# A change to a kernel

A Trainium2 kernel in Tile. Each change is traced through the code before it is run; then its result is given, and at the end why.

## The kernel

This version passes the check below. Parts that the changes do not touch are left out, as marked.

~~~python
from contextlib import ExitStack, nullcontext
import concourse.bass as bass
import concourse.tile as tile
from concourse import bass_isa, mybir
from concourse._compat import with_exitstack
from concourse.masks import make_identity
F32 = mybir.dt.float32
F32R = mybir.dt.float32r
BF16 = mybir.dt.bfloat16
U8 = mybir.dt.uint8
AF = mybir.ActivationFunctionType
ALU = mybir.AluOpType
AX = mybir.AxisListType
PSUM = bass.MemoryType.PSUM
P = 128
BN_EPS = 1e-6
LN_EPS = 1e-5
NEG_BIG = -9000000000000000.0
TINY = 1e-30
(G_ENC, B_ENC, MB_ENC, MG_ENC, MBETA_ENC, MB_DEC, MG_DEC, MBETA_DEC, Q_B, K_B) = range(10)
NPRM = 10
@with_exitstack
# ... lines 23 to 47 left out
):
    nc = tc.nc
    N, F = x.shape
    H = w0.shape[1]
    C = F // P
    NT = (N + P - 1) // P
    NFULL = N // P
    BLOCKS = [(i * P, min(P, N - i * P)) for i in range(NT)]
    BANK = 512
    Q = 32
    REST = N - NFULL * P
    assert 0 < REST <= Q and C * Q == P
    const = ctx.enter_context(tc.tile_pool(name="const", bufs=1))
    big = ctx.enter_context(tc.tile_pool(name="big", bufs=1))
    small = ctx.enter_context(tc.tile_pool(name="small", bufs=4))
    ident = const.tile([P, P], F32, name="ident")
    make_identity(nc, ident)
    prm_sb = const.tile([P, NPRM, C], F32, name="prm_sb")
    rdeg = const.tile([P, NT], F32, name="rdeg")
    ones = const.tile([P, P], F32, name="ones")
    nc.vector.memset(ones, 1.0)
    quarters = const.tile([P, C, Q], F32, name="quarters")
# ... lines 70 to 78 left out
    def rows_tile(name):
        return big.tile([P, NT, F], F32, tag="rows", name=name)
    def load_weight(pool, w, name):
        t = pool.tile([P, C, F], F32, tag=name, name=name)
        nc.sync.dma_start(t, w.rearrange("(c p) o -> p c o", p=P))
        return t
    def load_row(pool, v, name):
        t = pool.tile([P, F], F32, tag=name, name=name)
        nc.sync.dma_start(t, v.partition_broadcast(P))
        return t
    def inv_std(dst, var, eps):
        nc.vector.tensor_scalar(dst, var, eps, None, ALU.add)
        nc.scalar.activation(dst, dst, AF.Sqrt)
        nc.vector.reciprocal(dst, dst)
    def row_stats(y, n):
        st = small.tile([P, 6], F32, tag="ln_st", name="ln_st")
        nc.vector.bn_stats(st[:n], y)
        mv = small.tile([P, 2], F32, tag="ln_mv", name="ln_mv")
        nc.vector.bn_aggr(mv[:n], st[:n])
        rstd = small.tile([P, 1], F32, tag="ln_rstd", name="ln_rstd")
        inv_std(rstd[:n], mv[:n, 1:2], LN_EPS)
        return mv[:n, 0:1], rstd[:n]
    def layer_norm(dst, y, n):
        mean, rstd = row_stats(y, n)
        nc.vector.tensor_scalar(dst, y, mean, rstd, ALU.subtract, ALU.mult)
    def project_rows(ps, xt, w, n):
        for c in range(C):
            nc.tensor.matmul(ps[:n], xt[:, c, :n], w[:, c, :], start=(c == 0), stop=(c == C - 1))
    NHALF, HB, HP = 2, 3, 2
    HW = 2 * ((N + 3) // 4)
    assert HW <= HB * BANK and NT * P - N < P and NT % 2 == 0
    HSPAN = [(k * HW, min(HW, N - k * HW)) for k in range(NHALF)]
    BW = 2 * ((HW + 2 * HB - 1) // (2 * HB))
    HCH = [[(q * BW, min(BW, w - q * BW)) for q in range(HB)] for _, w in HSPAN]
    CHUNKS = [(h0 + q0, w) for (h0, _), ch in zip(HSPAN, HCH) for q0, w in ch]
    NCH = len(CHUNKS)
    PIECES = [(0, P), (P, CHUNKS[0][1] - P)] + CHUNKS[1:]
    SQ = 4
    SW = 2 * ((HW + 2 * SQ - 1) // (2 * SQ))
    SCH = [[(q * SW, min(SW, w - q * SW)) for q in range(SQ)] for _, w in HSPAN]
    BIG, GUARD = 1.0e30, 1.0 + 2.0**-21
    ORDER = list(range(NT // 2)) + [NT - 1] + list(range(NT // 2, NT - 1))
    ALONE, LAST = 3, 2
    assert ORDER.index(NT - 1) % 2 == ALONE % 2 == NT % 2 + 1
    KEPT = [(8, 11, 14, 18), (1, 4, 7, 9, 11, 14, 17, 20)]
    KEPT = [[ORDER[k] for k in places] for places in KEPT]
    zeros = const.tile([P, NT, NHALF], F32, name="zeros")
    nc.vector.memset(zeros, 0.0)
    dram = ctx.enter_context(tc.tile_pool(name="dram", bufs=1, space=bass.MemoryType.DRAM))
    adj_d = dram.tile([N, N], F32, name="adj_d")
    mqk_d = dram.tile([C, P, C, P], F32, name="mqk_d")
    wqT_d = dram.tile([P, C, P], F32, name="wqT_d")
    wkT_d = dram.tile([P, C, F], F32, name="wkT_d")
    qscale = float(1.0 / F**0.5)
    uq = const.tile([P, C], F32, name="uq")
    feats = ExitStack()
    pf = feats.enter_context(tc.tile_pool(name="feat", bufs=1, side="right"))
    with ExitStack() as l0:
        p0 = l0.enter_context(tc.tile_pool(name="l0", bufs=1))
        kept_d = {
            (hf, p, jt): dram.tile([P, HP, HW], F32, name=f"kept_{hf}_{p}_{jt}")
# ... lines 140 to 144 left out
        f1_d = dram.tile([H, N], F32, name="f1_d")
        SR = SQ * SW // 17
        assert SR <= P and SR * 17 == SQ * SW
        sum_d = dram.tile([H, NHALF, SQ, SW], F32, name="sum_d")
        rs_d = dram.tile([H, NHALF, SQ, SW], F32, name="rs_d")
        def feat_tile(name):
            return pf.tile([P, C, N], F32, tag="feat", name=name)
        ones32 = p0.tile([P, 32], F32, name="ones32")
        nc.vector.memset(ones32, 1.0)
        f2h = p0.tile([P, NT, H], F32, name="f2h")
        nc.vector.memset(f2h[:, NT - 1, :], 0.0)
        HR = (HB - 1) * Q + REST
        def copies(rows):
            for r in range(1, HB):
                nc.gpsimd.dma_start(rows[r * Q : r * Q + REST], rows[:REST])
        bm1 = p0.tile([P, C], F32, name="bm1")
        w0T_sb = p0.tile([P, H, P], F32, name="w0T_sb")
        xw = rows_tile("xw")
        xT_sb = feat_tile("xT_sb")
        def load_mlp(w, name):
            t = pf.tile([P, C, F], F32, tag="mlp_w", name=name)
            nc.sync.dma_start(t, w.rearrange("(c p) o -> p c o", p=P))
            return t
        def project(att, psum):
            held = pf.tile([P, C, F], F32, tag="mlp_w", name="held").rearrange("p c f -> p (c f)")
            w0x = held[:, : H * (P + 2)].rearrange("p (h e) -> p h e", h=H)
            v12 = att.tile([P, H, 2], F32, tag="v12", name="v12", bufs=1)
# ... lines 172 to 175 left out
            for ci, (c0, w) in enumerate(CHUNKS):
# ... lines 177 to 182 left out
                if HB <= ci and len(blocks) < 2:
                    j0 = P * len(blocks)
                    a = att.tile([P, HW], F32, tag="a", name="a", bufs=4)
# ... lines 186 to 188 left out
            pv = psum.tile([P, H, 2], F32, tag="psm0", name="pv")
# ... lines 190 to 196 left out
            stage, *f1b = [
                att.tile([P, HW], F32, tag="f1b", name=name, bufs=HP + 1)
                for name in ["f1_rows"] + ["f1b"] * HP
            ]
            def f1_rows(ci, dst):
                c0, w = CHUNKS[ci]
                pf = psum.tile([P, BANK], F32, tag=f"psm{ci % 2}", name="pf")
                for h in range(H):
                    nc.tensor.matmul(
                        pf[32 * h : 32 * h + 32, :w],
                        wv1[:, h, :],
                        xT_sb[:, h, c0 : c0 + w],
                        start=True,
                        stop=True,
                    )
                nc.vector.tensor_copy(dst[:, :w], pf[:, :w])
# ... lines 213 to 220 left out
            def values_of(jt):
                j0, n = BLOCKS[jt]
                pxw = psum.tile([P, H // HP, BANK], F32, tag=f"po{jt % HB}", name="pxw")
# ... lines 224 to 244 left out
            AT_ONCE = NT - 5
            for jt in range(AT_ONCE):
                values_of(jt)
            def rest(step):
                with tc.issue_after(step.ins):
                    for jt in range(AT_ONCE, NT):
                        values_of(jt)
                    for ci in range(HB, NCH):
                        c0, w = CHUNKS[ci]
                        f1c = att.tile([P, BW], F32, tag="rs", name="f1c")
                        f1_rows(ci, f1c)
                        nc.gpsimd.dma_start(f1_d[:, c0 : c0 + w], f1c[0 : 32 * H : 32, :w])
                    copies(xw[:, NT - 1, :])
                    copies(f2h[:, NT - 1, :])
                    nc.vector.tensor_scalar(bm1, prm_sb[:, MB_DEC, :], 1.0, None, ALU.subtract)
            return f1b, blocks, spread, rest
        def spread_sums(att, hf, p):
            w = HSPAN[hf][1]
            t = att.tile([P, HP, HW], F32, tag="rb", name="rb", bufs=1)
# ... lines 264 to 275 left out
        def attention_pass(values, first, att, psum, finish, f1b=None, blocks=(), spread=None, rest=None, taken={}):
            def count(hf, jt, att, a=None):
                h0, w = HSPAN[hf]
                j0, n = BLOCKS[jt]
                if a is None:
                    a = att.tile([P, HW], F32, tag="a", name="a", bufs=3)
                    nc.sync.dma_start(a[:n, :w], adj_d[j0 : j0 + n, h0 : h0 + w])
                z = att.tile([P, HW], U8, tag="z", name="z", bufs=1)
# ... lines 284 to 292 left out
            def form(hf, p, jt, att, prepare, f1b, tv):
# ... lines 294 to 298 left out
                else:
                    a = att.tile([P, HW], F32, tag="a", name="a", bufs=4 if first else 3)
# ... lines 301 to 316 left out
                if prepare:
                    z = att.tile([P, HW], F32, tag="z", name="z", bufs=1)
# ... lines 319 to 346 left out
            def sum_tiles():
                return [
                    psum.tile([P, BANK], F32, tag=f"psm{k}", name="psm", bufs=1) for k in range(HP)
                ]
# ... lines 351 to 354 left out
            for hf, (h0, w) in enumerate(HSPAN):
                for p in range(H // HP):
                    prepare = first and p == 0
                    if f1b is None or not prepare or hf > 0:
# ... lines 359 to 362 left out
                        if first:
                            f1b = [
                                att.tile([P, HW], F32, tag="f1b", name="f1b", bufs=HP + 1)
# ... lines 366 to 370 left out
                        else:
                            both = att.tile([P, HP, HW], F32, tag="f1b", name="f1b", bufs=2)
# ... lines 373 to 380 left out
                    for place, jt in enumerate(ORDER):
# ... lines 382 to 384 left out
                        t = att.tile([P, HP, HW], F32, tag="t", name="t", bufs=4)
# ... lines 386 to 404 left out
                        if po is None:
                            both = [
                                psum.tile([P, HP, BANK], F32, tag=f"po{q}", name="po", bufs=1)
# ... lines 408 to 434 left out
                        else:
                            whole, m = [], P
                            for k, tag in enumerate(("z", "pair")):
                                both = att.tile([P, HW], F32, tag=tag, name="pair", bufs=1)
# ... lines 439 to 457 left out
        def elu(pool, ps, w, bias=None, less=-1.0, dst=None, last=False):
            r = pool.tile([P, BW], F32, tag="elu_r", name="elu_r", bufs=4)[:, :w]
            m = pool.tile([P, BW], F32, tag="elu_m", name="elu_m", bufs=2)[:, :w]
# ... lines 461 to 464 left out
            if last:
                ready = small.tile([P, 1], F32, tag="ready", name="ready")
# ... lines 467 to 471 left out
        def stats_tile(name, k):
            return p0.tile([P, C, k, 6], F32, tag=name, name=name)
        def batch_scale(stats, gamma, name, more=0):
            mv = pf.tile([P, C, 2], F32, name=f"{name}_mv")
            for c in range(C):
                k = stats.shape[2] - (more if c + 1 < C else 0)
                nc.vector.bn_aggr(mv[:, c, :], stats[:, c, :k].rearrange("p k s -> p (k s)"))
            scale = pf.tile([P, C], F32, name=f"{name}_scale")
            inv_std(scale, mv[:, :, 1], BN_EPS)
            nc.vector.tensor_tensor(scale, scale, prm_sb[:, gamma, :], ALU.mult)
            return scale, mv[:, :, 0]
        ready = [None]
        def batch_shift(scale, mean, beta, name):
            shift = pf.tile([P, C], F32, name=f"{name}_shift")
            nc.vector.tensor_tensor(shift, mean, scale, ALU.mult)
            ready[0] = nc.vector.tensor_tensor(shift, prm_sb[:, beta, :], shift, ALU.subtract)
            return shift
# ... lines 489 to 504 left out
        bias = p0.tile([P, 2, C], F32, name="enc_bias")
        with (
            tc.tile_pool(name="att_a", bufs=2) as att,
            tc.tile_pool(name="ps_a", bufs=1, space=PSUM) as psum,
        ):
# ... lines 510 to 513 left out
            def keep(hf, p, po, sums):
# ... lines 515 to 524 left out
                sm = [att.tile([P, BW], F32, tag="rs", name="sm") for _ in range(HP)]
                if not final:
# ... lines 527 to 533 left out
                    few = att.tile([SR, HP, 17], F32, tag="few", name="few", bufs=1)
# ... lines 535 to 540 left out
                    def scaled(k, r, counted):
                        h = HP * p + k
                        q0, qw = SCH[hf][r]
                        dst = ft[:, h, h0 + q0 : h0 + q0 + qw]
                        if not counted:
                            nc.vector.tensor_tensor(dst, dst, rb[:, k, q0 : q0 + qw], ALU.mult)
                        else:
                            nc.vector.bn_stats(stats[:, h, SQ * hf + r, :], dst)
# ... lines 549 to 554 left out
                sel = att.tile([P, HW], F32, tag="a", name="sel", bufs=4)
# ... lines 556 to 560 left out
                for k in range(HP):
# ... lines 562 to 565 left out
                    for r, (q0, qw) in enumerate(SCH[hf]):
                        pb = psum.tile(
# ... lines 568 to 587 left out
            for name, w in (("wq", wq), ("wk", wk)):
                for part in range(2):
                    tag = "z" if len(raws) == 3 else "a"
                    t = att.tile([P, HW], F32, tag=tag, name=name, bufs=1 if tag == "z" else 4)
# ... lines 592 to 599 left out
            for k, wt in enumerate((wqT, wkT)):
                for o in range(C):
                    slot = o % 2
                    tp = psum.tile([P, BANK], F32, tag=f"psm{slot}", name="tp_w", bufs=1)
# ... lines 604 to 611 left out
        with (
            tc.tile_pool(name="att_c", bufs=1) as att,
            tc.tile_pool(name="ps_c", bufs=1, space=PSUM) as psum,
        ):
            mqk = emb[:, NT - 3 * C : NT - 2 * C, :]
            def merged(c):
                ps = psum.tile([P, F], F32, tag="misc", name="ps_m", bufs=2)
                for o in range(C):
                    nc.tensor.matmul(
                        ps,
                        wqT[:, o, c * P : (c + 1) * P],
                        wkT[:, o, :],
                        start=(o == 0),
                        stop=(o == C - 1),
                    )
                nc.scalar.activation(mqk[:, c, :], ps, AF.Copy, scale=qscale)
# ... lines 628 to 630 left out
            pm = small_product(
                psum.tile([P, F], F32, tag="misc", name="ps_shift", bufs=2),
# ... lines 633 to 656 left out
            pu = small_product(
                psum.tile([P, F], F32, tag="misc", name="ps_u", bufs=2),
# ... lines 659 to 664 left out
            for ci, (c0, w) in enumerate(CHUNKS):
                pss = []
                for o in range(C):
                    if o % HP == 0:
                        slot = (C * ci + o) // HP % HB
                        pair = psum.tile([P, HP, BANK], F32, tag=f"po{slot}", name="ps_mlp")
# ... lines 671 to 689 left out
                while turned < NT and sum(BLOCKS[turned]) <= c0 + w:
                    j0, n = BLOCKS[turned]
                    tp = psum.tile([P, C, P], F32, tag="misc", name="tp_emb", bufs=2)
# ... lines 693 to 726 left out
            def load_x(x_held, ci):
                c0, w = PIECES[ci]
                nc.sync.dma_start(
                    x_held[ci], xT[:, c0 : c0 + w].rearrange("(c p) j -> p c j", p=P)
                )
            def decode(hf, p, po, rb):
                h0, w = HSPAN[hf]
                if p == 0:
                    linked = att.tile([P, HW], BF16, tag="linked", name="linked")
# ... lines 736 to 743 left out
                def take(k, q):
                    h = HP * p + k
                    q0, qw = HCH[hf][q]
                    nc.vector.scalar_tensor_tensor(
                        t[:, h, q0 : q0 + qw],
                        po[HB * k + q][:, :qw],
                        scale2[:, h : h + 1],
                        rb[:, k, q0 : q0 + qw],
                        ALU.mult,
                        ALU.mult,
                    )
                def shifted(k, q):
                    h = HP * p + k
                    q0, qw = HCH[hf][q]
                    y = t[:, h, q0 : q0 + qw]
                    nc.vector.scalar_tensor_tensor(
                        y, y, shift2[:, h : h + 1], linked[:, q0 : q0 + qw], ALU.add, ALU.mult
                    )
                def turn(k, q):
                    h = HP * p + k
                    q0, qw = HCH[hf][q]
                    y = t[:, h, q0 : q0 + qw]
                    ps = po[HB * k + q]
                    if not final:
                        ps = psum.tile([P, BANK], F32, tag="misc", name="ps_y", bufs=2)
                    nc.tensor.matmul(ps[:, :qw], w0T_sb[:, h, :], y, start=True, stop=True)
                    elu(att, ps[:, :qw], qw, dst=y)
                def mlp(q, o, st, wide, part=None):
# ... lines 772 to 776 left out
                    ps = psum.tile([P, BANK], F32, tag="misc", name="ps_dec", bufs=2)
# ... lines 778 to 786 left out
                    if wide:
                        if o == 0:
                            st["r"] = att.tile([P, HP, HW], F32, tag="t", name="r_dec", bufs=4)
# ... lines 790 to 801 left out
                    def add(dst, y, r, o, nth):
                        nc.vector.tensor_tensor(dst, y, r, ALU.add)
                        nc.vector.bn_stats(stats[:, o, nth, :], dst)
# ... lines 805 to 816 left out
                def after(k, q):
                    shifted(k, q)
                    turn(k, q)
# ... lines 820 to 832 left out
                def begin(q):
                    for k in range(HP):
                        take(k, q)
                    for k in range(HP):
                        shifted(k, q)
                def turns(q):
                    for k in range(HP):
                        turn(k, q)
# ... lines 841 to 863 left out
                rest = [
                    att.tile([P, HP, HW], F32, tag="t", name=name, bufs=4).rearrange(
# ... lines 866 to 872 left out
                w1_sb = pf.tile([P, C, F], F32, tag="mlp_w", name="w1_sb")
# ... lines 874 to 893 left out
        dsum = small.tile([P, NT], F32, tag="dsum", name="dsum")
# ... lines 895 to 900 left out
    with (
        tc.tile_pool(name="l1", bufs=1) as p1,
        tc.tile_pool(name="l1ps", bufs=2, space=PSUM) as psum,
        ExitStack() as main,
    ):
        hid_hi = p1.tile([P, NT, F], F32R, name="hid_hi")
        hid_lo = p1.tile([P, NT, F], F32R, name="hid_lo")
        nc.gpsimd.memset(hid_hi[:, NT - 1, :].bitcast(F32), 0.0)
        work = main.enter_context(tc.tile_pool(name="l1w", bufs=2))
        with tc.tile_pool(name="l1a", bufs=1) as pre:
# ... lines 911 to 914 left out
            for ci, (c0, w) in enumerate(PIECES):
# ... lines 916 to 925 left out
                while turned < NT and sum(BLOCKS[turned]) <= c0 + w:
                    it = turned
                    i0, n = BLOCKS[it]
                    tp = psum.tile([P, C, P], F32, tag="po0", name="tp_out")
                    for c in range(C):
                        nc.tensor.transpose(tp[:n, c, :], ot[:, c, i0 : i0 + n], ident)
                    ps = psum.tile([P, F], F32, tag="po1", name="ps_hid")
# ... lines 933 to 935 left out
                    less = small.tile([P, 1], F32, tag="less", name="less")
                    nc.vector.tensor_scalar(less[:n], mean, rstd, -1.0, ALU.mult, ALU.mult)
                    nc.scalar.activation(xs[:n, it, :], rows, AF.Identity, bias=less[:n], scale=rstd)
                    full = pre.tile([P, F], F32, tag="full", name="full")
# ... lines 940 to 953 left out
        pw2 = l2_weights.enter_context(tc.tile_pool(name="l2wt", bufs=1, side="right"))
        G = 4
        later = []
        for g in range(0, NT, G):
# ... lines 958 to 965 left out
            pos = {
                it: psum.tile([P, F], F32, tag=f"po{it - g}", name="ps_nb", bufs=1 + (it - g < 2))
                for it in group
            }
            for jt, (j0, m) in enumerate(BLOCKS):
# ... lines 971 to 973 left out
                raw = work.tile([P, G * P], F32, tag="raw", name="raw", bufs=5)
                a = work.tile([P, G * P], F32R, tag="at", name="at", bufs=3)
# ... lines 976 to 1003 left out
    featp = ctx.enter_context(tc.tile_pool(name="featp", bufs=1))
    GROUP = 2
    HF = F // 2
    assert NT % GROUP == 0 and NFULL == NT - 1 and HF == 2 * P
    GROUPS = [[g, g + 1] for g in range(0, NT, GROUP)]
    NG = len(GROUPS)
    REMNANT = NG - 1
    GSPAN = [(g[0] * P, sum(BLOCKS[it][1] for it in g)) for g in GROUPS]
    GW = GROUP * P
    x2_d = dram.tile([N, F], F32, name="x2_d")
    x3_d = dram.tile([N, F], F32, name="x3_d")
    v3_d = dram.tile([N, F], F32, name="v3_d")
    def key_tile(name):
        t = featp.tile([P, C, NFULL * P + Q], F32, tag="keys", name=name)
        nc.vector.memset(t[:, :, N:], 0.0)
        return t
    def transpose_rows(psum, dst, rows, n, copy):
        tp = psum.tile([P, C, P], F32, tag="tp", name="tp")
        for c in range(C):
            nc.tensor.transpose(tp[:, c, :n], rows[:n, c * P : (c + 1) * P], ident[:n, :n])
        copy(dst, tp[:, :, :n])
    def project_wide(psum, w, xt, width, put):
        for o in range(C):
            ps = psum.tile([P, BANK], F32, tag="tp", name="ps_wide")
            for c in range(C):
                nc.tensor.matmul(
                    ps[:, :width],
                    w(c, o),
                    xt(c),
                    start=(c == 0),
                    stop=(c == C - 1),
                )
            put(o, ps[:, :width])
    def softmax_layer(att, psum, later, keys, vals, query, score, weigh, load_rest, finish, mirror):
        full, S, apart, vals4, po = vals
        def key_order(gi):
            half = NG // 2 + 1
            late = list(range(half)) + [REMNANT] + list(range(half, REMNANT))
            if not mirror:
                return late if gi else list(range(NG))
            early = [g for g in late if g < gi]
            late = [g for g in late if g >= gi]
            place = {g: (k + 0.5) / len(early) for k, g in enumerate(early)}
            place |= {g: (k + 0.5) / len(late) for k, g in enumerate(late)}
            order = sorted(place, key=place.get)
            assert order[0] != REMNANT
            return order
        kept = {
            (g, gi): dram.tile([GSPAN[gi][1], GW], F32, name=f"scores_{g}_{gi}")
# ... lines 1053 to 1055 left out
        def rows_of(g, dst, src):
            if g != REMNANT:
                return [(dst, src.rearrange("(b p) i -> p b i", p=P))]
            return [(dst[:, 0, :], src[:P]), (dst[:REST, 1, :], src[P:])]
        def load_a(gi, g):
            c0, w = GSPAN[gi]
            j0, m = GSPAN[g]
            a = att.tile([P, GROUP, GW], F32, tag="a", name="a_cols", bufs=4)
            src = adjT[j0 : j0 + m, c0 : c0 + w]
            if g != REMNANT:
                nc.sync.dma_start(a[:, :, :w], src.rearrange("(b p) i -> p b i", p=P))
                return a
            nc.vector.memset(a[:, 1, :], 0.0)
            nc.sync.dma_start(a[:, 0, :w], src[:P])
            for r in range(0, P, Q):
                nc.sync.dma_start(a[r : r + REST, 1, :w], src[P:])
            return a
        def one_score(st, k):
# ... lines 1074 to 1077 left out
            ps = psum.tile([P, GROUP, GW], F32, tag="ps_s", name="ps_s")
            e = att.tile([P, GROUP, GW], F32, tag="e", name="e", bufs=LAG + 2)
            sizes = [BLOCKS[it][1] for it in GROUPS[gi]]
            if mirror and g < gi:
                s = att.tile([P, GROUP, GW], F32, tag="q", name="s_kept", bufs=2)
# ... lines 1083 to 1091 left out
            else:
                own = mirror and g == gi
                for jb, jt in enumerate(GROUPS[g]):
                    j = BLOCKS[jt][0]
                    if jt == NT - 1:
                        parts = psum.tile([P, BANK], F32, tag="tp", name="ps_parts")
# ... lines 1098 to 1119 left out
                    if own and jb == 0 and g != REMNANT:
                        s = att.tile([P, GROUP, GW], F32, tag="x", name="s_own", bufs=4)
# ... lines 1122 to 1124 left out
            if mirror and g > gi:
                s = att.tile([P, GROUP, GW], F32, tag="x", name="s_raw", bufs=4)
# ... lines 1127 to 1131 left out
            if k == 1:
                st["mx"] = att.tile([P, GROUP, GW], F32, tag="mx", name="mx", bufs=1)
# ... lines 1134 to 1138 left out
        def in_pairs(g, w, do, *tiles):
            if g != REMNANT:
                do([t[:, :, :w] for t in tiles])
            else:
                do([t[:, 0, :w] for t in tiles])
                do([t[:REST, 1, :w] for t in tiles])
        def largest(st):
# ... lines 1146 to 1149 left out
            tp = psum.tile([P, C, P], F32, tag="tp", name="tp_mx")
            nm = small.tile([P, GROUP], F32, tag="nm", name="nm")
            dg = att.tile([P, GROUP, P], F32, tag="dg", name="dg", bufs=1)
# ... lines 1153 to 1168 left out
        def spread(st):
            gi, dg = st["gi"], st["dg"]
            w = GSPAN[gi][1]
            pb = psum.tile([P, BANK], F32, tag="tp", name="pb")
# ... lines 1173 to 1182 left out
            st["nmax"] = att.tile([P, GW], F32, tag="nmax", name="nmax", bufs=2)
            nc.scalar.copy(st["nmax"][:, :w], pb[:, :w])
        def begin_exp(st, k):
            w = GSPAN[st["gi"]][1]
            e = st["e"][k][:, :, :w]
            nm = st["nmax"][:, :w].unsqueeze(1).to_broadcast([P, GROUP, w])
            nc.vector.tensor_tensor(e, e, nm, ALU.add)
            nc.scalar.activation(e, e, AF.Exp)
        def end_exp(st, k):
# ... lines 1192 to 1194 left out
            if k == 0:
                st["acc"] = att.tile([P, GROUP, GW], F32, tag="acc", name="acc", bufs=1)
                nc.vector.tensor_copy(st["acc"][:, :, :w], e[:, :, :w])
            else:
                acc = st["acc"]
                in_pairs(g, w, lambda p: nc.vector.tensor_tensor(*p, ALU.add), acc, acc, e)
            if weigh:
                weigh(e[:, :, :w], load_a(gi, g)[:, :, :w])
            if g != REMNANT:
                t = att.tile([P, 2 * GROUP, P], F32, tag="T", name="T", bufs=2)
                if gi == REMNANT:
                    d = t.rearrange("p q i -> p (q i)")[:, :w]
                    nc.vector.tensor_tensor(d, e[:, 1, :w], e[:, 0, :w], ALU.subtract)
# ... lines 1208 to 1213 left out
                st.setdefault("t", {})[k] = t
            if k == NG - 1:
                row_sums(st)
        def row_sums(st):
            gi = st["gi"]
            pr = psum.tile([P, BANK], F32, tag="tp", name="pr")
            rs = small.tile([P, GROUP], F32, tag="rs", name="rs")
            for b, it in enumerate(GROUPS[gi]):
                n = BLOCKS[it][1]
                for jb in range(GROUP):
                    nc.tensor.matmul(
                        pr[:n, b : b + 1],
                        st["acc"][:, jb, b * P : b * P + n],
                        ones[:, 0:1],
                        start=(jb == 0),
                        stop=(jb == GROUP - 1),
                    )
                nc.vector.reciprocal(rs[:n, b : b + 1], pr[:n, b : b + 1])
            st["rs"] = rs
        def one_sum(st, k):
            gi, g = st["gi"], st["order"][k]
            w = GSPAN[gi][1]
            e = st["e"][k]
            last = k == NG - 1
            def product(bank, half, lhsT, rhs, rows=slice(0, P), first=None):
                nc.tensor.matmul(
                    po[bank][rows, half, :],
                    lhsT,
                    rhs,
                    start=(k == 0 and half == 0) if first is None else first,
                    stop=last,
                    skip_group_check=True,
                )
            if gi == REMNANT:
                i = [slice(0, P), slice(w - Q, w)]
                if g != REMNANT:
                    d = st["t"].pop(k).rearrange("p q i -> p (q i)")
                    v0, v1 = full[:, GROUP * g, :], full[:, GROUP * g + 1, :]
                    terms = [
                        (0, e[:, 0], v0[:, :HF]),
                        (0, e[:, 1], v1[:, :HF]),
                        (1, e[:, 0], S[:, g, 0, :]),
                        (1, d, v1[:, HF:]),
                    ]
                    for n, (half, x, v) in enumerate(terms):
                        product(0, half, x[:, i[0]], v, first=(k == 0 and n == 0))
                    for n, (half, x, v) in enumerate(terms):
                        product(
                            1, 0, x[:, i[1]], v, rows=slice(n * Q, (n + 1) * Q), first=(k == 0)
                        )
                else:
                    for jb, n in ((0, P), (1, REST)):
# ... lines 1266 to 1270 left out
                        for half in range(2):
                            quarter = 2 * half + jb
                            product(
                                1, 0, e[:n, jb, i[1]],
                                full[:n, NT - 2 + jb, half * HF : (half + 1) * HF],
                                rows=slice(quarter * Q, (quarter + 1) * Q),
                            )
                return
            i1, i2 = slice(0, P), slice(P, GW)
            if g == REMNANT:
                v = full[:, NT - 2, :]
                product(0, 1, e[:, 0, i1], v[:, :HF])
                product(2, 1, e[:, 0, i2], v[:, HF:])
                product(1, 1, e[:, 0, i1], v[:, HF:])
                product(3, 0, e[:, 0, i2], apart)
                for n, (bank, half, i) in enumerate(((0, 1, i1), (2, 1, i2), (1, 1, i1), (3, 0, i2))):
# ... lines 1287 to 1298 left out
        def end(st):
            gi, rs, r = st["gi"], st["rs"], st["r"]
            c = att.tile([P, GROUP, F], F32, tag="c", name="c", bufs=1)
            if gi == REMNANT:
                nc.scalar.copy(c[:, 1, :HF], po[1][:, 0, :])
                picked = psum.tile([P, BANK], F32, tag="tp", name="ps_po4")
                for n in range(C):
                    own = slice((n + 1) * Q - REST, (n + 1) * Q)
                    nc.tensor.matmul(
                        picked[:REST, n // 2 * HF : (n // 2 + 1) * HF],
                        ident[:, own],
                        c[:, 1, :HF],
                        start=(n % 2 == 0),
                        stop=(n % 2 == 1),
                    )
                parts = [po[0].rearrange("p h f -> p (h f)"), picked]
            else:
                at = [[c[:, b, h * HF : (h + 1) * HF] for h in range(2)] for b in range(GROUP)]
                add = lambda d, x, y: nc.vector.tensor_tensor(d, x, y, ALU.add)
                nc.scalar.copy(at[0][0], po[0][:, 0, :])
# ... lines 1319 to 1325 left out
                parts = [c[:, 0, :], c[:, 1, :]]
            for b, it in enumerate(GROUPS[gi]):
                n = BLOCKS[it][1]
                later.extend(finish(it, parts[b][:n], rs[:n, b : b + 1], r[:n, b, :]))
        states = {}
        total = NG * NG
        def score_step(t):
            gi, k = divmod(t, NG)
            if k == 0:
                states[gi] = {"gi": gi, "e": [], "q": query(gi), "order": key_order(gi)}
            one_score(states[gi], k)
            if k == 0 and gi > 0:
                spread(states[gi - 1])
        def score_end(t):
            gi, k = divmod(t, NG)
            if k == NG - 1:
                largest(states[gi])
                if t == total - 1:
                    spread(states[gi])
        def exp_step(t, do):
            if 0 <= t < total:
                do(states[t // NG], t % NG)
        def sum_step(t):
            gi, k = divmod(t, NG)
            if k == NG - 2:
                states[gi]["r"] = load_rest(gi)
            one_sum(states[gi], k)
            if k == NG - 1:
                end(states.pop(gi))
            return gi, states[gi]["order"][k] if gi in states else None
# ... lines 1356 to 1372 left out
    store = l2_values.enter_context(tc.tile_pool(name="store", bufs=1))
    sup = store.tile([P, NT, F], F32, name="sup")
    natt = const.tile([P, NT], F32, name="natt")
    nc.vector.memset(natt, -3.0e38)
    with (
        tc.tile_pool(name="l2w", bufs=2) as work,
        tc.tile_pool(name="l2ps", bufs=4, space=PSUM) as psum,
    ):
        PRE = [list(range(g, min(g + 3, NT))) for g in range(0, NT - 1, 3)]
        if NT % 3 == 1:
            PRE[-1].append(NT - 1)
        PW = sum(BLOCKS[it][1] for it in PRE[-1])
        for gi, group in enumerate(PRE):
# ... lines 1386 to 1388 left out
            xt = work.tile([P, C, max(PW, 3 * P)], F32, tag="xt", name="xt_g")
# ... lines 1390 to 1401 left out
            for b, it in enumerate(group):
                i0, n = BLOCKS[it]
                ps = psum.tile([P, F], F32, tag="pr", name="ps_sup")
                for c in range(C):
# ... lines 1406 to 1411 left out
                    )
                nc.scalar.copy(sup[:n, it, :], ps[:n])
                xn = work.tile([P, F], F32, tag="xn", name="xn")
                nc.vector.scalar_tensor_tensor(
# ... lines 1416 to 1425 left out
        m1 = small.tile([P, 1], F32, tag="m1", name="m1")
        nc.vector.tensor_reduce(m1, natt, AX.X, ALU.max)
        m2 = small.tile([P, 1], F32, tag="m2", name="m2")
        nc.gpsimd.partition_all_reduce(m2, m1, P, bass_isa.ReduceOp.max)
        nc.vector.tensor_scalar(m2, m2, -1.0, None, ALU.mult)
        s1 = small.tile([P, 1], F32, tag="s1", name="s1")
        nc.scalar.activation(natt, natt, AF.Exp, bias=m2, accum_out=s1)
        s2 = small.tile([P, 1], F32, tag="s2", name="s2")
        nc.gpsimd.partition_all_reduce(s2, s1, P, bass_isa.ReduceOp.add)
        nc.vector.reciprocal(s2, s2)
        nc.vector.tensor_scalar(natt, natt, s2, None, ALU.mult)
    l2_weights.close()
    LAG = NG + 1
    with (
        tc.tile_pool(name="att", bufs=2) as att,
        tc.tile_pool(name="att_ps", bufs=2, space=PSUM) as psum,
    ):
        neg_big = att.tile([P, 1], F32, name="neg_big", bufs=1)
        nc.vector.memset(neg_big, NEG_BIG)
        later = []
        held = rows_tile("held").rearrange("p t f -> p (t f)")
        taken = [0]
        def room(size):
            taken[0] += size
            assert taken[0] <= NT * F
            return held[:, taken[0] - size : taken[0]]
        S = room(REMNANT * 3 * HF).rearrange("p (g k f) -> p g k f", g=REMNANT, k=3)
        apart = room(HF)
        vals4 = room(HF)
# ... lines 1455 to 1457 left out
        po = [
            psum.tile([P, GROUP, HF], F32, tag=f"po{b}", name="po", bufs=1) for b in range(4)
        ]
        vals = sup, S, apart, vals4, po
        def combine(g):
            v0, v1 = sup[:, GROUP * g, :], sup[:, GROUP * g + 1, :]
            b11, b12, b21, b22 = v0[:, :HF], v0[:, HF:], v1[:, :HF], v1[:, HF:]
            tt = nc.vector.tensor_tensor
            tt(S[:, g, 0, :], b12, b22, ALU.add)
            tt(S[:, g, 2, :], b11, b12, ALU.subtract)
            tt(S[:, g, 1, :], S[:, g, 0, :], b11, ALU.subtract)
            tt(b12, b21, S[:, g, 1, :], ALU.subtract)
        def combine_rest():
            v, few = sup[:, NT - 2, :], sup[:REST, NT - 1, :]
            nc.vector.tensor_tensor(apart, v[:, :HF], v[:, HF:], ALU.subtract)
            for n, half in enumerate((0, 1, 1, 0)):
                nc.gpsimd.dma_start(
                    vals4[n * Q : n * Q + REST], few[:, half * HF : (half + 1) * HF]
                )
            own = slice(3 * Q, 3 * Q + REST)
            nc.gpsimd.dma_start(less4[own], few[:, HF:])
            nc.vector.tensor_tensor(vals4[own], vals4[own], less4[own], ALU.subtract)
        def masked(e, ps, a):
            nc.scalar.activation(a, a, AF.Identity, bias=neg_big[: a.shape[0]], scale=1.0e30)
            nc.vector.scalar_tensor_tensor(e, a, NEG_BIG, ps, ALU.max, ALU.min)
        def times_adj(e, a):
            nc.vector.tensor_tensor(e, e, a, ALU.mult)
        def load_rows(src):
            def load(gi):
                i0, w = GSPAN[gi]
                r = att.tile([P, GROUP, F], F32, tag="r", name="r", bufs=1)
                if gi != REMNANT:
                    nc.sync.dma_start(
                        r, src[i0 : i0 + w].rearrange("(b p) f -> p b f", p=P)
                    )
                else:
                    nc.sync.dma_start(r[:, 0, :], src[i0 : i0 + P])
                    nc.sync.dma_start(r[:REST, 1, :], src[i0 + P : i0 + w])
                return r
            return load
        def finish2(it, po, rs, y):
            i0, n = BLOCKS[it]
            nc.vector.tensor_tensor(rs, rs, natt[:n, it : it + 1], ALU.mult)
            nc.vector.scalar_tensor_tensor(y, po, rs, y, ALU.mult, ALU.add)
            def norm():
                layer_norm(y, y, n)
                transpose_rows(psum, hT[:, :, i0 : i0 + n], y, n, nc.scalar.copy)
            def project():
                ps = psum.tile([P, F], F32, tag="tp", name="ps_v")
                project_rows(ps, hT[:, :, i0 : i0 + n], wv_sb, n)
                v = att.tile([P, F], F32, tag="T", name="v3", bufs=2)
                nc.scalar.copy(v[:n], ps[:n])
                nc.gpsimd.dma_start(v3_d[i0 : i0 + n], v[:n])
                nc.gpsimd.tensor_tensor(y, y, bv_sb[:n], ALU.add)
                nc.gpsimd.dma_start(x3_d[i0 : i0 + n], y)
            return [norm, project]
        step2, order2 = softmax_layer(
# ... lines 1515 to 1522 left out
            load_rows(x2_d),
            finish2,
            True,
        )
        mqk = []
        def weights3():
            for o in range(C):
                t = att.tile([P, C, P], F32, tag="x", name=f"mqk{o}", bufs=4)
                nc.sync.dma_start(t, mqk_d[o])
                mqk.append(t)
        def query(gi):
            c0, w = GSPAN[gi]
            q = att.tile([P, C, GW], F32, tag="q", name="q", bufs=2)
# ... lines 1536 to 1545 left out
        def biased(e, ps, a):
            nc.vector.scalar_tensor_tensor(e, a, 2.0, ps, ALU.mult, ALU.add)
        def finish3(it, po, rs, y):
            i0, n = BLOCKS[it]
            nc.vector.scalar_tensor_tensor(y, po, rs, y, ALU.mult, ALU.add)
            def rest():
                layer_norm(y, y, n)
                queue = nc.sync if it in GROUPS[-1] else nc.gpsimd
                queue.dma_start(out[i0 : i0 + n, :], y)
            return [rest]
        step3, _ = softmax_layer(
# ... lines 1557 to 1564 left out
            load_rows(x3_d),
            finish3,
            False,
        )
        def reload(g):
            i0, w = GSPAN[g]
            if g != REMNANT:
                nc.gpsimd.dma_start(
                    sup[:, GROUP * g : GROUP * (g + 1), :],
                    v3_d[i0 : i0 + w].rearrange("(b p) f -> p b f", p=P),
                )
            else:
                nc.gpsimd.dma_start(sup[:, NT - 2, :], v3_d[i0 : i0 + P])
                nc.gpsimd.dma_start(sup[:REST, NT - 1, :], v3_d[i0 + P : i0 + w])
        steps = NG * NG
        start3 = steps + 5
        last2 = steps + LAG - 1
        nc.sync.dma_start(wv_sb, wv.rearrange("(c p) o -> p c o", p=P))
        nc.sync.dma_start(bv_sb, bv.partition_broadcast(P))
        final = [g for g in order2(REMNANT) if g != REMNANT]
        for t in range(start3 + steps + LAG):
            if t == steps:
                weights3()
            if t < steps + LAG:
                step2(t, LAG)
            if t >= start3:
                step3(t - start3, LAG)
            if 1 <= t <= REMNANT:
                combine(t - 1)
            if t == NG:
                combine_rest()
            k = t - (last2 - NG + 1)
            if 0 <= k < NG and order2(REMNANT)[k] != REMNANT:
                reload(order2(REMNANT)[k])
            if 2 <= k < NG + 2:
                g = order2(REMNANT)[k - 2]
                if g != REMNANT:
                    combine(g)
# ... lines 1603 to 1613 left out
    def cols(v):
        return np.asarray(v).reshape(4, 128).T
# ... lines 1616 to 1651 left out
def kernel(**inputs):
# ... lines 1653 to 1657 left out
    for name, a in _laid_out(inputs).items():
        a = np.ascontiguousarray(a)
        arrays[f"in_{name}_dram"] = a
        args.append(
            nc.dram_tensor(
# ... lines 1663 to 1665 left out
    args.append(
        nc.dram_tensor("out_0_dram", inputs["x"].shape, F32, kind="ExternalOutput").ap()
# ... lines 1668 to 1673 left out
~~~

## The check

Each version is built for the chip and then run in the instruction-level simulator with its race detector on. The run must end, and the outputs must be finite and agree with the reference within bounds. A version can fail by a data race, a semaphore race, a deadlock, NaN or inf, wrong values, a read of memory that it has not written, or a refusal by the build. The simulator fills memory that was never written with NaN and refuses most reads of bytes that still belong to an earlier tile. Tile gives a tile its slot at its first write; tiles of one tag take their slots in the order in which the code first writes them, while other ready work may be reordered; a deadlock over slots is found when the kernel is built. The race detector takes semaphore waits and drains, with what follows from them, as order. Queue order serves between TensorE's matmuls and transposes, except in the row-tile case below; on another engine it does not order a compute instruction's write after an earlier compute instruction's read, whatever the distance. It also counts as data races, when nothing orders them, two engines on one PSUM bank and 32-partition quadrant, reads included; two matmuls from different row tiles of one tiling mode into one bank and quadrant; and two Pool instructions in which different Q7 cores both read or both write the same 16 partitions, the cores being counted from each operand's start partition. A wait on an engine's compute instruction covers its earlier compute instructions. Most reads of SBUF or PSUM bytes last written under another tensor's name are refused, padding included.

## Change 1, to the kernel above

~~~diff
--- before.py
+++ after.py
@@ -1013,6 +1013,7 @@
     x2_d = dram.tile([N, F], F32, name="x2_d")
     x3_d = dram.tile([N, F], F32, name="x3_d")
     v3_d = dram.tile([N, F], F32, name="v3_d")
+    v2_d = dram.tile([P, NG - 1, HF], F32, name="v2_d")
     def key_tile(name):
         t = featp.tile([P, C, NFULL * P + Q], F32, tag="keys", name=name)
         nc.vector.memset(t[:, :, N:], 0.0)
@@ -1034,7 +1035,9 @@
                     stop=(c == C - 1),
                 )
             put(o, ps[:, :width])
-    def softmax_layer(att, psum, later, keys, vals, query, score, weigh, load_rest, finish, mirror):
+    def softmax_layer(
+        att, psum, later, keys, vals, query, score, weigh, load_rest, finish, mirror, plain_from
+    ):
         full, S, apart, vals4, po = vals
         def key_order(gi):
             half = NG // 2 + 1
@@ -1200,7 +1203,7 @@
                 in_pairs(g, w, lambda p: nc.vector.tensor_tensor(*p, ALU.add), acc, acc, e)
             if weigh:
                 weigh(e[:, :, :w], load_a(gi, g)[:, :, :w])
-            if g != REMNANT:
+            if g != REMNANT and gi < plain_from:
                 t = att.tile([P, 2 * GROUP, P], F32, tag="T", name="T", bufs=2)
                 if gi == REMNANT:
                     d = t.rearrange("p q i -> p (q i)")[:, :w]
@@ -1216,18 +1219,20 @@
                 row_sums(st)
         def row_sums(st):
             gi = st["gi"]
+            w = GSPAN[gi][1]
+            acc = st["acc"]
+            nc.vector.tensor_tensor(acc[:, 0, :w], acc[:, 0, :w], acc[:, 1, :w], ALU.add)
             pr = psum.tile([P, BANK], F32, tag="tp", name="pr")
             rs = small.tile([P, GROUP], F32, tag="rs", name="rs")
             for b, it in enumerate(GROUPS[gi]):
                 n = BLOCKS[it][1]
-                for jb in range(GROUP):
-                    nc.tensor.matmul(
-                        pr[:n, b : b + 1],
-                        st["acc"][:, jb, b * P : b * P + n],
-                        ones[:, 0:1],
-                        start=(jb == 0),
-                        stop=(jb == GROUP - 1),
-                    )
+                nc.tensor.matmul(
+                    pr[:n, b : b + 1],
+                    acc[:, 0, b * P : b * P + n],
+                    ones[:, 0:1],
+                    start=True,
+                    stop=True,
+                )
                 nc.vector.reciprocal(rs[:n, b : b + 1], pr[:n, b : b + 1])
             st["rs"] = rs
         def one_sum(st, k):
@@ -1247,14 +1252,13 @@
             if gi == REMNANT:
                 i = [slice(0, P), slice(w - Q, w)]
                 if g != REMNANT:
-                    d = st["t"].pop(k).rearrange("p q i -> p (q i)")
                     v0, v1 = full[:, GROUP * g, :], full[:, GROUP * g + 1, :]
-                    terms = [
-                        (0, e[:, 0], v0[:, :HF]),
-                        (0, e[:, 1], v1[:, :HF]),
-                        (1, e[:, 0], S[:, g, 0, :]),
-                        (1, d, v1[:, HF:]),
-                    ]
+                    terms = [(0, e[:, 0], v0[:, :HF]), (0, e[:, 1], v1[:, :HF])]
+                    if gi < plain_from:
+                        d = st["t"].pop(k).rearrange("p q i -> p (q i)")
+                        terms += [(1, e[:, 0], S[:, g, 0, :]), (1, d, v1[:, HF:])]
+                    else:
+                        terms += [(1, e[:, 0], v0[:, HF:]), (1, e[:, 1], v1[:, HF:])]
                     for n, (half, x, v) in enumerate(terms):
                         product(0, half, x[:, i[0]], v, first=(k == 0 and n == 0))
                     for n, (half, x, v) in enumerate(terms):
@@ -1277,6 +1281,23 @@
                             )
                 return
             i1, i2 = slice(0, P), slice(P, GW)
+            if gi >= plain_from:
+                for jb, jt in enumerate(GROUPS[g]):
+                    if jt != NT - 1:
+                        for b, i in enumerate((i1, i2)):
+                            for h in range(2):
+                                product(
+                                    2 * b + h,
+                                    0,
+                                    e[:, jb, i],
+                                    full[:, jt, h * HF : (h + 1) * HF],
+                                    first=(k == 0 and jb == 0),
+                                )
+                        continue
+                    for n, bank, i in ((0, 0, i1), (1, 1, i1), (2, 3, i2), (0, 2, i2)):
+                        own = slice(n * Q, n * Q + REST)
+                        product(bank, 0, e[own, 1, i], vals4[own])
+                return
             if g == REMNANT:
                 v = full[:, NT - 2, :]
                 product(0, 1, e[:, 0, i1], v[:, :HF])
@@ -1311,7 +1332,9 @@
                         start=(n % 2 == 0),
                         stop=(n % 2 == 1),
                     )
-                parts = [po[0].rearrange("p h f -> p (h f)"), picked]
+                parts = [[po[0].rearrange("p h f -> p (h f)")], [picked]]
+            elif gi >= plain_from:
+                parts = [[po[2 * b + h][:, 0, :] for h in range(2)] for b in range(GROUP)]
             else:
                 at = [[c[:, b, h * HF : (h + 1) * HF] for h in range(2)] for b in range(GROUP)]
                 add = lambda d, x, y: nc.vector.tensor_tensor(d, x, y, ALU.add)
@@ -1323,10 +1346,12 @@
                 add(at[1][1], at[0][1], po[2][:, 1, :])
                 add(at[0][1], at[0][1], po[1][:, 1, :])
                 add(at[1][0], at[1][0], po[3][:, 0, :])
-                parts = [c[:, 0, :], c[:, 1, :]]
+                parts = [[c[:, 0, :]], [c[:, 1, :]]]
             for b, it in enumerate(GROUPS[gi]):
                 n = BLOCKS[it][1]
-                later.extend(finish(it, parts[b][:n], rs[:n, b : b + 1], r[:n, b, :]))
+                later.extend(
+                    finish(it, [x[:n] for x in parts[b]], rs[:n, b : b + 1], r[:n, b, :])
+                )
         states = {}
         total = NG * NG
         def score_step(t):
@@ -1411,6 +1436,8 @@
                         stop=(c == C - 1),
                     )
                 nc.scalar.copy(sup[:n, it, :], ps[:n])
+                if it % GROUP == 0 and it < NT - GROUP:
+                    nc.gpsimd.dma_start(v2_d[:, it // GROUP, :], sup[:, it, HF:])
                 xn = work.tile([P, F], F32, tag="xn", name="xn")
                 nc.vector.scalar_tensor_tensor(
                     xn[:n],
@@ -1436,6 +1463,7 @@
         nc.vector.tensor_scalar(natt, natt, s2, None, ALU.mult)
     l2_weights.close()
     LAG = NG + 1
+    PLAIN_FROM = 6
     with (
         tc.tile_pool(name="att", bufs=2) as att,
         tc.tile_pool(name="att_ps", bufs=2, space=PSUM) as psum,
@@ -1495,10 +1523,15 @@
                     nc.sync.dma_start(r[:REST, 1, :], src[i0 + P : i0 + w])
                 return r
             return load
-        def finish2(it, po, rs, y):
+        def add_up(parts, rs, y):
+            w = F // len(parts)
+            for k, x in enumerate(parts):
+                own = y[:, k * w : (k + 1) * w]
+                nc.vector.scalar_tensor_tensor(own, x, rs, own, ALU.mult, ALU.add)
+        def finish2(it, parts, rs, y):
             i0, n = BLOCKS[it]
             nc.vector.tensor_tensor(rs, rs, natt[:n, it : it + 1], ALU.mult)
-            nc.vector.scalar_tensor_tensor(y, po, rs, y, ALU.mult, ALU.add)
+            add_up(parts, rs, y)
             def norm():
                 layer_norm(y, y, n)
                 transpose_rows(psum, hT[:, :, i0 : i0 + n], y, n, nc.scalar.copy)
@@ -1523,6 +1556,7 @@
             load_rows(x2_d),
             finish2,
             True,
+            PLAIN_FROM,
         )
         mqk = []
         def weights3():
@@ -1545,9 +1579,9 @@
             return q[:, :, :w]
         def biased(e, ps, a):
             nc.vector.scalar_tensor_tensor(e, a, 2.0, ps, ALU.mult, ALU.add)
-        def finish3(it, po, rs, y):
+        def finish3(it, parts, rs, y):
             i0, n = BLOCKS[it]
-            nc.vector.scalar_tensor_tensor(y, po, rs, y, ALU.mult, ALU.add)
+            add_up(parts, rs, y)
             def rest():
                 layer_norm(y, y, n)
                 queue = nc.sync if it in GROUPS[-1] else nc.gpsimd
@@ -1565,6 +1599,7 @@
             load_rows(x3_d),
             finish3,
             False,
+            NG,
         )
         def reload(g):
             i0, w = GSPAN[g]
@@ -1581,7 +1616,6 @@
         last2 = steps + LAG - 1
         nc.sync.dma_start(wv_sb, wv.rearrange("(c p) o -> p c o", p=P))
         nc.sync.dma_start(bv_sb, bv.partition_broadcast(P))
-        final = [g for g in order2(REMNANT) if g != REMNANT]
         for t in range(start3 + steps + LAG):
             if t == steps:
                 weights3()
@@ -1593,6 +1627,10 @@
                 combine(t - 1)
             if t == NG:
                 combine_rest()
+            k = t - (PLAIN_FROM * NG - NG + LAG)
+            if 0 <= k < NG and order2(PLAIN_FROM - 1)[k] != REMNANT:
+                g = order2(PLAIN_FROM - 1)[k]
+                nc.gpsimd.dma_start(sup[:, GROUP * g, HF:], v2_d[:, g, :])
             k = t - (last2 - NG + 1)
             if 0 <= k < NG and order2(REMNANT)[k] != REMNANT:
                 reload(order2(REMNANT)[k])
~~~

### Trace

1. Hunks in order.
- `v2_d`: new DRAM tile [P, NG-1, HF].
- `softmax_layer` gains `plain_from`: 6 for layer 2, NG for layer 3.
- `end_exp`: tag "T" tile only when `gi < plain_from`.
- `row_sums`: VectorE folds `acc[:, 1, :w]` into `acc[:, 0, :w]`; one matmul per block into `pr` (tag "tp").
- `one_sum`, remnant query group: plain terms from `v0`, `v1`.
- `one_sum`, new plain path: banks `po[0..3]`, half 0; the last block uses `e[own, 1, i]` and `vals4[own]`.
- `end`: `parts` become lists; the plain path hands `po` slices to `finish`.
- l2 loop: GpSimd DMA of `sup[:, it, HF:]` to `v2_d`.
- `add_up`, `finish2`, `finish3`: one VectorE instruction per part.
- Main loop: `final` removed; DMA `v2_d` back into `sup[:, GROUP * g, HF:]`.

2. Sizes. `C * Q == P` gives C = 4, F = 512, HF = 256, GW = 256. `KEPT` indexes `ORDER[20]` and NT is even, so NT ≥ 22; N is not printed, and NT = 22 is used: NG = 11, REMNANT = 10, LAG = 12, steps = 121. The plain path then covers layer 2, gi = 6..9, and the remnant branch gi = 10. Each `po[b]` is 2 × 256 × 4 = 2048 bytes, one bank.

3. Is `v2_d` written before it is read? The store runs for even `it` < 20, so `v2_d[:, 0..9, :]`, all full blocks with n = 128, just after `nc.scalar.copy(sup[:n, it, :], ps[:n])`. The restore reads g ≠ REMNANT, 0..9. All covered, under one name. The source is SBUF, legal for a DMA.

4. Is the restore placed correctly? `combine` overwrites `b12 = sup[:, 2g, HF:]` at t = 1..10. The restore index is k = t − (66 − 11 + 12) = t − 67. `step` is left out. `last2 = steps + LAG - 1` = 132 together with the reload offset `last2 - NG + 1` = 122 = 110 + 12 places `sum_step(t - LAG)` in step t. Group 5 therefore sums key `order[k]` at t = 55 + 12 + k = 67 + k, traced in `step2` before the restore in the same trip. First trip t = 67, middle t = 72, last t = 77; group 6 starts at t = 78. The Strassen readers come first, the plain readers after, and Tile tracks both on `sup`. Closed.

5. Does `row_sums` read unwritten `acc`? `tensor_copy(st["acc"][:, :, :w], e[:, :, :w])` at k = 0 writes both halves on all 128 partitions, and `order[0]` is never REMNANT. The remnant adds `[:, 0, :w]` and, of half 1, only `[:REST, 1]`. For gi = 10, w = 128 + REST, and block 1 reads columns 128..128+REST, inside `:w`. Both SBUF inputs start at partition 0. Two start=True matmuls share `pr`, but neither accumulates afterwards, so cleared bits cost nothing.

6. PSUM flags in the plain path. At k = 0, jb = 0 each of the four banks gets `first=True` over 128 partitions; everything later accumulates. For g = REMNANT, k ≠ 0, so `start=(k == 0 and half == 0)` is False. In the gi = REMNANT branch, `first=(k == 0 and n == 0)` clears bank 0, and term 2 overwrites half 1 where the bits are clear, then term 3 adds. Sums are right.

7. Values of the last block. `vals4` quarters hold halves (0, 1, 1, 0) at partitions 0, 32, 64, 96, the last less `less4`. The tuples use n = 0 → bank 0 (b 0, h 0), n = 1 → bank 1 (b 0, h 1), n = 2 → bank 3 (b 1, h 1), n = 0 → bank 2 (b 1, h 0). All halves match and quarter 3 is avoided. That `e[own, 1]` holds copies in each quarter is suggested by `load_a`'s four loads; `one_score` is partly left out.

8. Row tiles. The four small matmuls use row tiles 0, 32, 64, 0 and banks 0, 1, 3, 2: no bank receives two different small row tiles within one group. Their neighbours are the K = 128 matmuls of jt = 20, another tiling mode, where queue order serves. The next group's small matmuls use the same tile per bank, with VectorE reads between. The change from gi = 5, whose tiles are in left-out lines, has `end`'s reads and waits in between. No conflict is shown.

9. `add_up` on PSUM: one tensor input from PSUM (`x`), `own` in SBUF, `rs` a pointer scalar. Four banks, only VectorE reading; the next group's start=True matmul waits on those reads by Tile's tracking. With one part, w = 512 and the instruction equals the old one; `picked[:n]` is [REST, 512].

10. Tile `c`. `c = att.tile([P, GROUP, F], F32, tag="c", name="c", bufs=1)` is still called in `end` for every gi. In the branch `elif gi >= plain_from` nothing writes or reads it, for gi = 6..9. A slot is given at the first write, so these four tiles never take one, and the remnant's `nc.scalar.copy(c[:, 1, :HF], ...)` takes the slot after gi = 5 releases it. No slot cycle follows from the printed lines. How the release of a tile with no accessor is handled, the Trainium skill does not say; the verdict cannot rest on it.

11. Tag "T". For gi ≥ 6 the tile is skipped and its `pop` is skipped too: the remnant branch pops only under `gi < plain_from`, and the plain path returns before the Strassen lines. Lines 1208–1213 sit inside the same `if`. Layer 3 has `plain_from = NG`, so all its groups keep the old path. Fewer "T" tiles compete with `v3` for the two slots, which removes waits and adds none.

12. Removal of `final`. The passing version binds it just before the loop, and the printed loop body never uses it. Lines 1603–1613 are left out; whether they use it cannot be read. The `final` in `keep` and `turn` belongs to earlier functions run before this binding existed.

13. Later reloads. `reload` at t = 122.. overwrites `sup` after the remnant group's sum of the same key, which now reads `v0[:, HF:]` as restored at t = 67..77; `combine(g)` two trips later rebuilds `S` for layer 3, whose sums begin at t = 126 + 12 = 138. Order holds. SBUF and PSUM gain no tile.

14. Weighing. No printed line gives a fault. The riskiest new access is the restore into `sup[:, GROUP * g, HF:]`, closed by `k = t - (PLAIN_FROM * NG - NG + LAG)` following group 5's sum in the same trip. Next come the small row-tile matmuls, closed by one tile per bank. The remaining risks are the unused `c` at build time and the unseen lines. The forecast is a pass.

Verdict before the run: it passes the check (chance of passing: 66 in 100).

### Result

The version passed the check. It also gave the right result on a Trainium2 chip.

## Why change 1 passed

A near version failed with a data race:

~~~text
PsumBankConflict: PSUM bank conflict (core 0): PE WRITE(po_7794) and the earlier PE WRITE(po_7794) both use PSUM bank 1, partitions 0-31, and nothing orders them: the earlier instruction is PE instruction #4673 and engine PE is only synchronized with PE instructions through #4657. PSUM collision: two Tensor Engine matmuls from different row tiles (stationary operands at SBUF partitions 32 and 0, tiling mode 32x128) write the same PSUM bank quadrant (partitions 0-127 and 0-127) without ordering. The PE array runs different row tiles of one tiling mode concurrently; on trn2 this is NRT error 1004 (PSUM_COLLISION) at 4 or more fp32 columns per matmul and silently wrong sums at 1-2 columns.
[cut]
~~~

From that version to this one (the hunks that bear on the fault; 3 others are left out):

~~~diff
--- before.py
+++ after.py
@@ -1286,16 +1286,16 @@
                     if jt != NT - 1:
                         for b, i in enumerate((i1, i2)):
-                            nc.tensor.matmul(
-                                po[b].rearrange("p h f -> p (h f)"),
-                                e[:, jb, i],
-                                full[:, jt, :],
-                                start=(k == 0 and jb == 0),
-                                stop=last,
-                                skip_group_check=True,
-                            )
+                            for h in range(2):
+                                product(
+                                    2 * b + h,
+                                    0,
+                                    e[:, jb, i],
+                                    full[:, jt, h * HF : (h + 1) * HF],
+                                    first=(k == 0 and jb == 0),
+                                )
                         continue
-                    for n, bank, half, i in ((0, 0, 0, i1), (1, 1, 1, i2), (0, 1, 0, i2), (2, 0, 1, i1)):
+                    for n, bank, i in ((0, 0, i1), (1, 1, i1), (2, 3, i2), (0, 2, i2)):
                         own = slice(n * Q, n * Q + REST)
-                        product(bank, half, e[own, 1, i], vals4[own])
+                        product(bank, 0, e[own, 1, i], vals4[own])
                 return
             if g == REMNANT:
@@ -1333,7 +1333,7 @@
                         stop=(n % 2 == 1),
                     )
-                parts = [po[0].rearrange("p h f -> p (h f)"), picked]
+                parts = [[po[0].rearrange("p h f -> p (h f)")], [picked]]
             elif gi >= plain_from:
-                parts = [po[b].rearrange("p h f -> p (h f)") for b in range(GROUP)]
+                parts = [[po[2 * b + h][:, 0, :] for h in range(2)] for b in range(GROUP)]
             else:
                 at = [[c[:, b, h * HF : (h + 1) * HF] for h in range(2)] for b in range(GROUP)]
~~~

The new plain path could most easily have broken at its four small matmuls for the last block. Their stationary operands `e[own, 1, i]` start at partition `n * Q`, so each n is a different row tile. The Trainium skill, "PSUM — Partial Sum Buffer", states the deciding rule: two matmuls from different row tiles of one tiling mode must not write one bank and quadrant unsynchronised, and at 4 or more fp32 columns this raises error 1004. The message agrees; these matmuls write HF = 256 columns.

The near version kept both halves of a block in one bank. Its tuples `(1, 1, 1, i2), (0, 1, 0, i2)` send row tiles 32 and 0 into `po[1]` back to back. That is likely the reported pair: bank 1, "SBUF partitions 32 and 0, tiling mode 32x128". Its tuples for bank 0 use row tiles 0 and 64, the same hazard, which the printed message does not report.

This version uses `((0, 0, i1), (1, 1, i1), (2, 3, i2), (0, 2, i2))`: row tiles 0, 32, 64, 0 into banks 0, 1, 3, 2, one per bank. `product(2 * b + h, ...)` starts each bank, and `po[2 * b + h][:, 0, :]` reads the same layout back. The chip run gave the right result too.

The trace in hindsight. Step 8 decided it, though step 14 ranked it second.

Step 8 is false once: "The next group's small matmuls use the same tile per bank" fails from group 9 to 10. Bank 1 takes row tile 32, then `e[:n, jb, i[1]]` from partition 0; the VectorE reads between groups order them.

Step 2 took NT = 22 as a choice; `HW <= HB * BANK` and the odd `NT // 2` fix it.

Steps 4 and 13 rested on the left-out `step`, step 7 on `one_score`, steps 11 and 12 on unseen lines. The pass settles these and step 10's unused `c`.

To carry over. When a change adds accumulating matmuls whose stationary operands start at partitions 0, 32 or 64, list row tile against PSUM bank for each one. Check that no bank and quadrant takes two row tiles of one tiling mode without a wait or an explicit drain between them.
